# A change to a kernel

A Trainium2 kernel in raw Bass. Each change is traced through the code before it is run; then its result is given, and at the end why.

## The inputs

The reference program's inputs, by name, type and shape:

~~~text
L0_attn_x: float32 [2, 1024, 128]
L0_attn_ln_l_g: float32 [128]
L0_attn_ln_l_b: float32 [128]
L0_attn_ln_g_g: float32 [128]
L0_attn_ln_g_b: float32 [128]
L0_attn_wl_in: float32 [384, 128]
L0_attn_bl_in: float32 [384]
L0_attn_wl_out: float32 [128, 128]
L0_attn_bl_out: float32 [128]
L0_attn_wg_in: float32 [384, 128]
L0_attn_bg_in: float32 [384]
L0_attn_wg_out: float32 [128, 128]
L0_attn_bg_out: float32 [128]
L0_ffn_index_b: int32 [256]
L0_ffn_index_t: int32 [256]
L0_ffn_sw1: float32 [64, 128]
L0_ffn_sb1: float32 [64]
L0_ffn_sw2: float32 [64, 128]
L0_ffn_sb2: float32 [64]
L0_ffn_sw3: float32 [128, 64]
L0_ffn_sb3: float32 [128]
L0_ffn_s_ln_g: float32 [64]
L0_ffn_s_ln_b: float32 [64]
L0_ffn_sg_w: float32 [1, 128]
L0_ffn_sg_b: float32 [1]
L0_ffn_eg_w: float32 [8, 128]
L0_ffn_eg_b: float32 [8]
L0_ffn_exp_bias: float32 [8]
L0_ffn_ew1: float32 [8, 64, 128]
L0_ffn_eb1: float32 [8, 64]
L0_ffn_ew2: float32 [8, 64, 128]
L0_ffn_eb2: float32 [8, 64]
L0_ffn_ew3: float32 [8, 128, 64]
L0_ffn_eb3: float32 [8, 128]
L0_ffn_sel_ln_g: float32 [64]
L0_ffn_sel_ln_b: float32 [64]
L1_attn_w_q: float32 [16, 64, 128]
L1_attn_w_k: float32 [16, 64, 128]
L1_attn_w_v: float32 [16, 64, 128]
L1_attn_w_o: float32 [128, 1024]
L1_ffn_gate_w: float32 [128, 8]
L1_ffn_w1: float32 [8, 128, 512]
L1_ffn_b1: float32 [8, 512]
L1_ffn_w2: float32 [8, 512, 128]
L1_ffn_b2: float32 [8, 128]
L2_attn_ln_w: float32 [2, 128]
L2_attn_ln_b: float32 [2, 128]
L2_attn_Wk: float32 [2, 128, 128]
L2_attn_Wv: float32 [2, 128, 128]
L2_attn_Wr: float32 [2, 128, 128]
L2_attn_Wo: float32 [2, 128, 128]
L2_ffn_wg1: float32 [128, 32]
L2_ffn_bg1: float32 [32]
L2_ffn_wg2: float32 [32, 8]
L2_ffn_w_in: float32 [8, 128, 256]
L2_ffn_w_out: float32 [8, 256, 128]
L3_attn_Wq: float32 [16, 128, 8]
L3_attn_Wk: float32 [16, 128, 8]
L3_attn_Wv: float32 [16, 128, 8]
L3_attn_gn_weight: float32 [128]
L3_attn_gn_bias: float32 [128]
L3_attn_Wout: float32 [128, 128]
L3_ffn_Wg: float32 [128, 8]
L3_ffn_W1: float32 [8, 128, 256]
L3_ffn_b1: float32 [8, 256]
L3_ffn_W2: float32 [8, 256, 128]
L3_ffn_b2: float32 [8, 128]
~~~

## The kernel

This version passes the check below. Parts that the changes do not touch are left out, as marked.

~~~python
from contextlib import ExitStack
import concourse.bass as bass
from concourse import mybir
F32 = mybir.dt.float32
I32 = mybir.dt.int32
BF16 = mybir.dt.bfloat16
ALU = mybir.AluOpType
ACT = mybir.ActivationFunctionType
AX = mybir.AxisListType
P = 128
D = 128
B = 2
T = 1024
NT = B * T // P
TB = T // P
GT = 4
NG = NT // GT
GW = GT * P
NE = 8
EPS = 1e-5
class Steps:
    def __init__(self, eng, sem):
        self.eng, self.sem, self.base, self.k, self.turn, self.per = eng, sem, 0, 0, None, 0
    def done(self, ins):
        ins.then_inc(self.sem, 1)
        self.k += 1
        at = self.base + self.k
        self.eng.wait_ge(self.sem, at if self.turn is None else self.turn * self.per + at)
    def loop(self, turn, per, first=0):
        self.base, self.k, self.turn, self.per = self.base + self.k - first * per, 0, turn, per
    def end(self, end):
        assert self.k == self.per, (self.k, self.per)
        self.base, self.k, self.turn = self.base + self.per * end, 0, None
class Core:
    def __init__(self, nc, ctx):
# ... lines 36 to 43 left out
        self.ps = ctx.enter_context(nc.psum_tensor("ps", [P, 8, 512], F32))
# ... lines 45 to 57 left out
    def sb(self, name, shape, dt=F32):
        return self.ctx.enter_context(self.nc.sbuf_tensor(name, shape, dt))
    def counted(self, name, total):
        if name not in self.shared:
            self.shared[name] = [self.sem(name), 0]
        sem, start = self.shared[name]
        self.shared[name][1] += total
        return Signal(sem, start)
    def ahead(self, name):
        return Signal(self.sem(name), 1)
    def sem(self, name):
        return self.ctx.enter_context(self.nc.semaphore(name))
# ... lines 70 to 84 left out
def rsqrt(dve, st, v, y, t):
    st.done(dve.tensor_scalar(t.bitcast(I32), v.bitcast(I32), 1, None, ALU.logical_shift_right))
    st.done(dve.tensor_scalar(y.bitcast(I32), t.bitcast(I32), -1.0, float(0x5F3759DF), ALU.mult, ALU.add))
    for _ in range(3):
        st.done(dve.scalar_tensor_tensor(t, y, -0.5, y, ALU.mult, ALU.mult))
        st.done(dve.tensor_tensor(t, t, v, ALU.mult))
        st.done(dve.scalar_tensor_tensor(y, t, 1.5, y, ALU.add, ALU.mult))
# ... lines 92 to 115 left out
    def __init__(self, sem, start):
        self.sem, self.start = sem, start
    def at(self, n):
        return self.start + n
class Norm:
    def __init__(self, k, n):
        self.rows = k.counted("rows_normed", NG)
        self.turned = k.counted("turned", NG)
        self.ready = k.counted("xT_ready", NG)
def norm_vector(dve, st, k, s, inner=False, src=None, dst=None):
    src = k.x if src is None else src
    dst = k.xn if dst is None else dst
    mean, rstd = row_stats(dve, st, src, k.stat, NT, D, k.small, inner)
    for t in range(NT):
        ins = dve.tensor_scalar(dst[:, t, :], src[:, t, :], mean[:, t:t + 1], rstd[:, t:t + 1],
                                ALU.subtract, ALU.mult)
        if s is not None and t % GT == GT - 1:
            ins.then_inc(s.rows.sem, 1)
    if s is None:
        st.done(ins)
def norm_tensor(pe, k, s):
    for g in range(NG):
        pe.wait_ge(s.rows.sem, s.rows.at(g + 1))
        if g >= 2:
            pe.wait_ge(s.ready.sem, s.ready.at(g - 1))
        for j in range(GT):
            ins = pe.transpose(k.ps[:, 6 + g % 2, j * P:(j + 1) * P], k.xn[:, g * GT + j, :], k.ident[:, :])
        ins.then_inc(s.turned.sem, 1)
def norm_scalar(act, k, s, scale=None, bias=None):
    for g in range(NG):
        act.wait_ge(s.turned.sem, s.turned.at(g + 1))
        dst, src = k.xnT[:, g * GW:(g + 1) * GW], k.ps[:, 6 + g % 2, :]
        if scale is None:
            ins = act.activation(dst, src, ACT.Copy)
        else:
            ins = act.activation(dst, src, ACT.Identity, bias=bias, scale=scale)
        ins.then_inc(s.ready.sem, 1)
# ... lines 153 to 183 left out
        ins = pe.matmul(k.ps[:, 4, t * NE:(t + 1) * NE], lhs, rhs, start=True, stop=True)
# ... lines 185 to 199 left out
    nf, S = s.nf, NE * s.nf
    with pe.Fori(0, NG) as g:
        def hidden(i):
            pe.wait_ge(s.hidden.sem, s.hidden.at(g * S + i + 1))
            e, f = divmod(i, nf)
            pe.matmul(k.ps[:, i % 2, :], w.w1[:, e, f * P:(f + 1) * P], k.xnT[:, bass.ts(g, GW)],
                      start=True, stop=True).then_inc(s.hidden_mm.sem, 1)
# ... lines 207 to 219 left out
def moe_scalar(act, k, s):
# ... lines 221 to 232 left out
    if w.b2 is not None:
        for g in range(NG):
            act.wait_ge(s.combT_ps.sem, s.combT_ps.at(g + 1))
            act.activation(k.combT[:, g * GW:(g + 1) * GW], k.ps[0:NE, g, :], ACT.Copy).then_inc(s.combT.sem, 1)
    S = NE * s.nf
    with act.Fori(0, NG) as g:
# ... lines 239 to 243 left out
def moe_vector(dve, st, k, s):
# ... lines 245 to 250 left out
    R = k.route
    lg = k.ps[:, 4, 0:NT * NE].rearrange("p (t e) -> p t e", e=NE)
    m1, m2, i1, tot = (k.small[:, 8 + q, :] for q in range(4))
    def wide(v):
        return v.unsqueeze(2).broadcast_to([P, NT, NE])
    def top(src, m, mask):
        st.done(dve.tensor_reduce(m, src, AX.X, ALU.max))
        st.done(dve.tensor_tensor(R[:, 3], src, wide(m), ALU.is_equal))
        st.done(dve.scalar_tensor_tensor(R[:, 3], R[:, 3], -float(NE), k.iota8[:, :, :], ALU.mult, ALU.add))
        st.done(dve.tensor_reduce(i1, R[:, 3], AX.X, ALU.min))
        st.done(dve.tensor_tensor(mask, R[:, 3], wide(i1), ALU.is_equal))
# ... lines 262 to 278 left out
        ins = dve.memset(k.acc[:, :, :], 0.0)
    st.done(ins)
    S = NE * s.nf
# ... lines 282 to 293 left out
class Causal:
    HEADS, DH = 16, 64
    PAIRS = HEADS // 2
    SCALE = DH ** -0.5
    UNITS = [(h, qts) for g in ([(0, 3), (1, 2)], [(4,), (5,), (6,), (7,)]) for h in range(2) for qts in g]
    U = len(UNITS)
    FIRST = 4
    SHARED = {0: ("q", 0), 1: ("k", 0), 2: ("y", 1, 0), 3: ("y", 1, 1), 4: ("q", 1), 5: ("k", 1),
# ... lines 302 to 306 left out
        self.q_out = k.sem(f"{n}_q_out")
        self.kv_out = k.sem(f"{n}_kv_out")
        self.scores = k.sem(f"{n}_scores")
# ... lines 310 to 318 left out
    def views(self, k):
        q, kT, v, self.pT, self.p, self.o, self.wb, self.den, self.rden, self.nm = carve(
            k.arena, (2, B * T), (B, T), (NT, P), (2, TB, GW), (2, T), (2, GW), (2, P), (NT, 2), (NT, 2), (2, 2))
        self.q = q.rearrange("p h (b n) -> p h b n", b=B)
        self.kT = kT
        self.v = v
    def quads(self, u):
        _, qts = self.UNITS[u]
        if len(qts) == 2:
            return [(qt, 0, qt + 1, i * GW) for i, qt in enumerate(qts)]
        return [(qts[0], 0, 4, 0), (qts[0], 4, qts[0] - 3, GW)]
def causal_pool(pool, k, s):
    w = s.w
    pool.wait_ge(w.loaded, w.loads)
    pool.wait_ge(s.norm.rows.sem, s.norm.rows.at(1))
    pool.tensor_copy(s.wb[:, 0, :], w.wq[:, 0:P]).then_inc(s.slices, 1)
    pool.tensor_copy(s.wb[:, 1, :], w.wk[:, 0:P]).then_inc(s.slices, 1)
    pool.wait_ge(s.slices, 2)
    pool.memset(s.q[64:128, 0, :, :], 0.0).then_inc(s.zeroed, 1)
# ... lines 338 to 341 left out
    with pool.Fori(1, s.PAIRS) as p:
        pool.wait_ge(s.proj, p * 12 - 2)
        pool.tensor_copy(s.wb[:, 0, :], w.wq[:, bass.ts(p, P)]).then_inc(s.slices, 1)
        pool.tensor_copy(s.wb[:, 1, :], w.wk[:, bass.ts(p, P)]).then_inc(s.slices, 1)
def causal_tensor(pe, k, s):
    w, U = s.w, s.U
    norm_tensor(pe, k, s.norm)
    pe.wait_ge(s.norm.ready.sem, s.norm.ready.at(NG))
    pe.wait_ge(s.zeroed, 4)
    def project(what, g, pair, b, bank):
        at = b * T + g * GW
        if what == "v":
            for j in range(GT):
                ins = pe.matmul(k.ps[:, bank, j * P:(j + 1) * P], k.xnT[:, at + j * P:at + (j + 1) * P],
                                w.wv[:, bass.ds(pair * P, P)], start=True, stop=True)
        else:
            ins = pe.matmul(k.ps[:, bank, :], s.wb[:, "qk".index(what), :], k.xnT[:, at:at + GW],
                            start=True, stop=True)
        ins.then_inc(s.proj, 1)
    def scores(f, b, u, free):
        h, qts = s.UNITS[u]
        if free is not None:
            pe.wait_ge(s.probs, free)
        if u == 0:
            pe.wait_ge(s.q_out, 2 * f + 1)
            pe.wait_ge(s.kv_out, 4 * f + 1)
        if u == s.FIRST:
            pe.wait_ge(s.q_out, 2 * f + 2)
            pe.wait_ge(s.kv_out, 4 * f + 2)
        for i, qt in enumerate(qts):
            lhs = s.q[:, h, b, qt * P:(qt + 1) * P]
            width = (qt + 1) * P
            for c in range(0, width, GW):
                n = min(GW, width - c)
                last = c + n == width
                bank = 2 * (u % 2) + (i if len(qts) == 2 else c // GW)
                pe.matmul(k.ps[:, bank, 0:n], lhs, s.kT[:, b, c:c + n],
                          start=True, stop=not last, skip_group_check=True)
            ins = pe.matmul(k.ps[:, bank, n - P:n], k.ident_bf[:, :], k.future[:, :],
                            start=False, stop=True, skip_group_check=True)
        ins.then_inc(s.scores, 1)
    def turn(f, u, first):
        for i, (_, kt, m, at) in enumerate(s.quads(u)):
            if not (first and u == 0):
                pe.wait_ge(s.probsT, (f * U + u) * 2 + (i - 1))
            for j in range(m):
                ins = pe.transpose(k.ps[:, 4 + i, j * P:(j + 1) * P],
                                   s.p[:, u % 2, at + j * P:at + (j + 1) * P], k.ident[:, :])
            ins.then_inc(s.probsT_ps, 1)
# ... lines 391 to 404 left out
    def output(n, h, pair, first=False):
        pe.wait_ge(s.o_out, n + 1)
        if not first:
            pe.wait_ge(s.y_used, n * 2 + h)
        for j in range(GT):
            ins = pe.matmul(k.ps[:, 7, j * P:(j + 1) * P], s.o[:, h, j * P:(j + 1) * P],
                            w.wo[:, bass.ds(pair * P, P)], start=True, stop=True)
        ins.then_inc(s.y_mm, 1)
    def shared(p, b, u, first, last):
# ... lines 414 to 429 left out
        if u in (1, 5):
            pe.wait_ge(s.q_out, 2 * f + (3 if u == 1 else 4))
        if u == 4 and first:
            pe.wait_ge(s.kv_out, 4 * f + 5)
# ... lines 434 to 440 left out
    def pair(p, first=False, last=False):
        for b in range(B):
            f, begin, end = p * B + b, first and b == 0, last and b == B - 1
            for u in range(U):
                if u < U - 2:
                    scores(f, b, u + 2, f * U + (u + 1))
                elif not end:
                    scores(f + 1, 1 - b, u + 2 - U, f * U + (u + 1))
                else:
                    pe.wait_ge(s.probs, f * U + (u + 1))
# ... lines 451 to 457 left out
    pe.wait_ge(s.slices, 2)
    for bank, (what, g) in enumerate((("q", 0), ("k", 0), ("q", 1), ("k", 1), ("v", 0), ("v", 1))):
        project(what, g, 0, 0, 2 + bank)
    pe.wait_ge(s.kv_out, 4)
    pe.wait_ge(s.q_out, 2)
    scores(0, 0, 0, None)
    scores(0, 0, 1, None)
    pair(0, first=True)
    with pe.Fori(1, s.PAIRS - 1) as p:
# ... lines 467 to 472 left out
def causal_scalar(act, k, s):
    U = s.U
    norm_scalar(act, k, s.norm)
    def q_copy(f, b, g, bank):
        act.wait_ge(s.proj, 6 * f + 2 * g + 1)
        for h in range(2):
            rows = slice(64 * h, 64 * h + 64)
            ins = act.activation(s.q[rows, h, b, g * GW:(g + 1) * GW], k.ps[rows, bank, :], ACT.Copy, scale=s.SCALE)
        ins.then_inc(s.q_out, 1)
    def exp(f, b, u, first):
        h, qts = s.UNITS[u]
        act.wait_ge(s.negmax, f * U + (u + 1))
        if not (first and u < 2):
            act.wait_ge(s.probsT_ps, (f * U + u) * 2 - 2)
        src = k.ps[:, 2 * (u % 2):2 * (u % 2) + 2, :].rearrange("p a b -> p (a b)")
        for i, qt in enumerate(qts):
            cols = slice(i * GW, i * GW + (qt + 1) * P)
            ins = act.activation(s.p[:, u % 2, cols], src[:, cols], ACT.Exp, bias=s.nm[:, u % 2, i:i + 1],
                                 accum_out=s.den[:, b * TB + qt, h:h + 1])
        ins.then_inc(s.probs, 1)
    def o_copy(n, first=False):
        act.wait_ge(s.o_mm, n + 1)
        if not first:
            act.wait_ge(s.y_mm, n * 2)
        for h in range(2):
            rows = slice(64 * h, 64 * h + 64)
            ins = act.activation(s.o[rows, h, :], k.ps[rows, 6, :], ACT.Copy)
        ins.then_inc(s.o_out, 1)
    def pair(p, first=False, last=False):
        for b in range(B):
            f, begin, end = p * B + b, first and b == 0, last and b == B - 1
            for u in range(U):
                exp(f, b, u, begin)
                if u in (1, s.FIRST + 1) and not end:
                    q_copy(f + 1, 1 - b, u // s.FIRST, 7)
                if u == 2 and not begin:
                    o_copy(f * 2 - 1)
                if u == s.FIRST + 2:
                    o_copy(f * 2, first=begin)
# ... lines 512 to 518 left out
def causal_vector(dve, st, k, s):
    U = s.U
    norm_vector(dve, st, k, s.norm)
    st.done(dve.memset(k.acc[:, :, :], 0.0))
    def kv_copy(what, f, b, g, bank):
        dve.wait_ge(s.proj, 6 * f + (2 * g + 2 if what == "k" else 5 + g))
        if what == "k":
            ins = dve.tensor_copy(s.kT[:, b, g * GW:(g + 1) * GW], k.ps[:, bank, :])
        else:
            tiles = b * TB + g * GT
            ins = dve.tensor_copy(s.v[:, tiles:tiles + GT, :], k.ps[:, bank, :].rearrange("p (j d) -> p j d", d=P))
        ins.then_inc(s.kv_out, 1)
    def negmax(f, u):
        _, qts = s.UNITS[u]
        dve.wait_ge(s.scores, f * U + (u + 1))
        src = k.ps[:, 2 * (u % 2):2 * (u % 2) + 2, :].rearrange("p a b -> p (a b)")
        for i, qt in enumerate(qts):
            ins = dve.tensor_reduce(s.nm[:, u % 2, i:i + 1], src[:, i * GW:i * GW + (qt + 1) * P], AX.X, ALU.max,
                                    negate=True)
        ins.then_inc(s.negmax, 1)
    def weights_out(f, u):
        h, _ = s.UNITS[u]
        for i, (qt, a, m, _) in enumerate(s.quads(u)):
            j = qt % GT
            dve.wait_ge(s.probsT_ps, (f * U + u) * 2 + (i + 1))
            dve.tensor_copy(s.pT[:, h, a:a + m, j * P:(j + 1) * P],
                            k.ps[:, 4 + i, 0:m * P].rearrange("p (i q) -> p i q", q=P)).then_inc(s.probsT, 1)
    def add(n, tiles, h, first=False):
        if h == 0:
            st.done(dve.reciprocal(s.rden[:, tiles:tiles + GT, :], s.den[:, tiles:tiles + GT, :]))
        dve.wait_ge(s.y_mm, n * 2 + (h + 1))
        if not (first and h == 0):
            dve.wait_ge(s.y_used, n * 2 + h)
        for j in range(GT):
            acc = k.acc[:, tiles + j, :]
            ins = dve.scalar_tensor_tensor(acc, k.ps[:, 7, j * P:(j + 1) * P],
                                           s.rden[:, tiles + j, h:h + 1], acc, ALU.mult, ALU.add)
        ins.then_inc(s.y_used, 1)
    def pair(p, first=False, last=False):
        for b in range(B):
            f, begin, end = p * B + b, first and b == 0, last and b == B - 1
            for u in range(U):
# ... lines 561 to 571 left out
                weights_out(f, u)
    for bank, what, g in ((3, "k", 0), (5, "k", 1), (6, "v", 0), (7, "v", 1)):
        kv_copy(what, 0, 0, g, bank)
    negmax(0, 0)
    negmax(0, 1)
# ... lines 577 to 587 left out
class Mix:
    LAYERS, DECAY = 2, 0.95
    def __init__(self, k, n, w):
        self.norm = Norm(k, n)
        self.w = w
        self.norms = [self.norm, Norm(k, f"{n}b")]
        self.kvr = k.sem(f"{n}_kvr")
        self.k_out = k.sem(f"{n}_k_out")
        self.kv = k.sem(f"{n}_kv")
        self.y = k.sem(f"{n}_y")
        self.o_mm = k.sem(f"{n}_o_mm")
        self.o_used = k.sem(f"{n}_o_used")
        self.h, self.kk, self.r, self.states, self.prod, self.decay = carve(
            k.arena, (NT, D), (NT * P,), (NT * P,), (NT * P,), (NT * P,), (T,))
# ... lines 602 to 626 left out
def mix_scalar(act, k, s):
    w = s.w
    act.wait_ge(w.loaded, w.loads)
    for i in range(s.LAYERS):
        norm_scalar(act, k, s.norms[i], scale=w.ln[:, 0, i:i + 1], bias=w.ln[:, 1, i:i + 1])
        for g in range(NG):
            act.wait_ge(s.kvr, i * NG + g + 1)
            if i:
                act.wait_ge(s.y, B)
            cols = slice(g * GW, (g + 1) * GW)
            act.activation(s.r[:, cols], k.ps[:, 3 * (g % 2) + 2, :], ACT.Sigmoid)
            act.activation(s.kk[:, cols], k.ps[:, 3 * (g % 2), :], ACT.Copy).then_inc(s.k_out, 1)
def mix_vector(dve, st, k, s):
    norm_vector(dve, st, k, None, dst=s.h)
    st.done(dve.memset(s.decay[:, :], s.DECAY))
    for i in range(s.LAYERS):
        norm_vector(dve, st, k, s.norms[i], src=s.h)
        for g in range(NG):
            n = i * NG + g
            dve.wait_ge(s.k_out, n + 1)
            cols = slice(g * GW, (g + 1) * GW)
            dve.scalar_tensor_tensor(s.kk[:, cols], s.kk[:, cols], 1.0 - s.DECAY, k.ps[:, 3 * (g % 2) + 1, :],
                                     ALU.mult, ALU.mult).then_inc(s.kv, 1)
            if g % (NG // B) == NG // B - 1:
                b = g // (NG // B)
                cols = slice(b * T, (b + 1) * T)
                dve.wait_ge(s.kv, n + 1)
                st.done(dve.tensor_tensor_scan(s.states[:, cols], s.decay[:, :], s.kk[:, cols], 0.0,
                                               ALU.mult, ALU.add))
                if i:
                    dve.wait_ge(s.o_mm, NG)
                dve.tensor_tensor(s.prod[:, cols], s.states[:, cols], s.r[:, cols], ALU.mult).then_inc(s.y, 1)
        for g in range(NG):
            n = i * NG + g
            dve.wait_ge(s.o_mm, n + 1)
            h = s.h[:, g * GT:(g + 1) * GT, :]
            ins = dve.tensor_tensor(h, k.ps[:, 6 + g % 2, :].rearrange("p (j d) -> p j d", d=D), h, ALU.add)
            ins.then_inc(s.o_used, 1)
        dve.wait_ge(s.o_used, (i + 1) * NG)
    st.done(dve.tensor_tensor(k.x[:, :, :], s.h[:, :, :], k.x[:, :, :], ALU.add))
class Retention:
    HEADS, DH = 16, 8
    R = HEADS // 4
    def __init__(self, k, n, w):
        self.norm, self.w = Norm(k, n), w
        self.xl_ready = k.sem(f"{n}_xl")
        self.proj = k.sem(f"{n}_proj")
        self.q_plain = k.sem(f"{n}_q_plain")
        self.q_out = k.sem(f"{n}_q_out")
        self.kv_out = k.sem(f"{n}_kv_out")
        self.scores = k.sem(f"{n}_scores")
        self.decayed = k.ahead(f"{n}_decayed")
        self.outer = k.sem(f"{n}_outer")
        self.state = k.sem(f"{n}_state")
        self.o_mm = k.ahead(f"{n}_o_mm")
        self.o_out = k.ahead(f"{n}_o_out")
        self.sums = k.sem(f"{n}_sums")
        self.averages = k.sem(f"{n}_averages")
        self.normed = k.sem(f"{n}_normed")
        self.y_mm = k.sem(f"{n}_y_mm")
        self.y_used = k.sem(f"{n}_y_used")
        (self.qm, self.oT, self.v, self.kd, self.S, self.KV, self.gs, self.gr) = carve(
            k.arena, (self.HEADS, GW), (self.R, NT * P), (GT, P), (GT, P), (self.R, P), (P,), (10, NT),
            (NT, 6))
        self.qT, self.kT, self.xl, self.qd = carve(k.xn.rearrange("p a b -> p (a b)"), (GW,), (GW,), (GW,), (GW,))
        self.pT = k.acc.rearrange("p t d -> p (t d)").rearrange("p (h l) -> p h l", l=P)
def retention_pool(pool, k, s):
    with pool.Fori(0, NG) as g:
        pool.wait_ge(s.norm.ready.sem, s.norm.ready.at(NG))
        pool.wait_ge(s.o_mm.sem, s.o_mm.at(GT * g))
        pool.tensor_copy(s.xl, k.xnT[:, bass.ts(g, GW)]).then_inc(s.xl_ready, 1)
def retention_tensor(pe, k, s):
    pe.sem_inc(s.o_mm.sem, 1)
    w = s.w
    pe.wait_ge(w.loaded, w.loads)
    norm_tensor(pe, k, s.norm)
    R = s.R
    with pe.Fori(0, NG) as g:
        pe.wait_ge(s.xl_ready, g + 1)
        pe.wait_ge(s.decayed.sem, s.decayed.at(g * GT * R))
        pe.matmul(k.ps[:, 0, :], w.wq[:, :], s.xl, start=True, stop=True)
        pe.matmul(k.ps[:, 1, :], w.wk[:, :], s.xl, start=True, stop=True)
        for bank, rhs in ((2, w.wk), (3, w.wv)):
            for j in range(GT):
                ins = pe.matmul(k.ps[:, bank, j * P:(j + 1) * P], s.xl[:, j * P:(j + 1) * P], rhs[:, :],
                                start=True, stop=True)
        ins.then_inc(s.proj, 1)
        def scores(c):
            for r in range(R):
                if c:
                    pe.wait_ge(s.decayed.sem, s.decayed.at((g * GT + c - 1) * R + r + 1))
                pe.matmul(k.ps[:, r, :], s.kT[:, c * P:(c + 1) * P], s.qm[:, 4 * r:4 * r + 4, c * P:(c + 1) * P],
                          start=True, stop=True).then_inc(s.scores, 1)
        pe.wait_ge(s.q_out, g + 1)
        pe.wait_ge(s.kv_out, g + 1)
        scores(0)
        for c in range(GT):
            n = g * GT + c
            if c + 1 < GT:
                scores(c + 1)
            pe.wait_ge(s.state, n + 1)
            pe.wait_ge(s.o_out.sem, s.o_out.at(n))
            for r in range(R):
                pe.matmul(k.ps[:, 4, r * P:(r + 1) * P], s.S[:, r, :], s.qd[:, c * P:(c + 1) * P],
                          start=(r == 0), stop=False, skip_group_check=True)
            pe.wait_ge(s.state, n + 1)
            pe.matmul(k.ps[:, 5, 0:P], s.kd[:, c, :], s.v[:, c, :], start=True, stop=True).then_inc(s.outer, 1)
            for r in range(R):
                pe.wait_ge(s.decayed.sem, s.decayed.at(n * R + r + 1))
                for q in range(4):
                    h = 4 * r + q
                    ins = pe.matmul(k.ps[32 * q:32 * q + 8, 4, r * P:(r + 1) * P], s.v[:, c, 8 * h:8 * h + 8],
                                    s.pT[:, h, :], start=False, stop=True, tile_position=(0, 32 * q),
                                    skip_group_check=True)
            ins.then_inc(s.o_mm.sem, 1)
    for i in range(2):
        pe.wait_ge(s.sums, i + 1)
        pe.matmul(k.ps[:, 5, i * 8:i * 8 + 8], w.average[:, :], s.gs[:, i, 0:8],
                  start=True, stop=True).then_inc(s.averages, 1)
    for g in range(NG):
        pe.wait_ge(s.normed, g // (NG // B) + 1)
        if g >= 2:
            pe.wait_ge(s.y_used, g - 1)
        for j in range(GT):
            t = g * GT + j
            for r in range(R):
                ins = pe.matmul(k.ps[:, 6 + g % 2, j * P:(j + 1) * P], s.oT[:, r, t * P:(t + 1) * P], w.wo[:, r, :],
                                start=(r == 0), stop=(r == R - 1), skip_group_check=True)
        ins.then_inc(s.y_mm, 1)
def retention_scalar(act, k, s):
    act.sem_inc(s.o_out.sem, 1)
    w = s.w
    act.wait_ge(w.loaded, w.loads)
    norm_scalar(act, k, s.norm)
    with act.Fori(0, NG) as g:
        act.wait_ge(s.proj, g + 1)
        act.activation(s.qT, k.ps[:, 0, :], ACT.Copy).then_inc(s.q_plain, 1)
        act.wait_ge(s.q_plain, g + 1)
        for h in range(s.HEADS):
            ins = act.activation(s.qm[:, h, :], s.qT, ACT.Copy, scale=w.rows[:, h:h + 1])
        ins.then_inc(s.q_out, 1)
        for c in range(GT):
            act.wait_ge(s.o_mm.sem, s.o_mm.at(g * GT + c + 1))
            act.activation(s.oT[:, :, bass.ds(g * GW + c * P, P)],
                           k.ps[:, 4, :].rearrange("p (r l) -> p r l", l=P), ACT.Copy).then_inc(s.o_out.sem, 1)
def retention_vector(dve, st, k, s):
    dve.sem_inc(s.decayed.sem, 1)
    w = s.w
    R = s.R
    dve.wait_ge(w.loaded, w.loads)
    norm_vector(dve, st, k, s.norm)
    st.done(dve.memset(s.S[:, :, :], 0.0))
    live = s.S.rearrange("p r (c z) -> p (r c) z", z=32)[:, :, 0:s.DH]
    with dve.Fori(0, NG) as g:
        st.loop(g, GT + 1)
        dve.wait_ge(s.proj, g + 1)
        dve.tensor_copy(s.kT, k.ps[:, 1, :])
        dve.tensor_copy(s.v[:, :, :], k.ps[:, 3, :].rearrange("p (j d) -> p j d", d=P))
        dve.tensor_tensor(s.kd[:, :, :], k.ps[:, 2, :].rearrange("p (j d) -> p j d", d=P),
                          w.kdec[:, :].unsqueeze(1).broadcast_to([P, GT, P]), ALU.mult)
        dve.wait_ge(s.q_plain, g + 1)
        dve.tensor_tensor(s.qd.rearrange("p (j d) -> p j d", d=P),
                          s.qT.rearrange("p (j d) -> p j d", d=P),
                          w.qdec[:, :].unsqueeze(1).broadcast_to([P, GT, P]), ALU.mult).then_inc(s.kv_out, 1)
        dve.tensor_scalar(live, live, w.keep[:, bass.ds(g, 1)], None, ALU.mult).then_inc(s.state, 1)
        for c in range(GT):
            n = g * GT + c
            for r in range(R):
                dve.wait_ge(s.scores, n * R + r + 1)
                dve.wait_ge(s.o_mm.sem, s.o_mm.at(n))
                dve.tensor_tensor(s.pT[:, 4 * r:4 * r + 4, :].rearrange("p (a b) l -> p a b l", b=2),
                                  k.ps[:, r, :].rearrange("p (a b l) -> p a b l", b=2, l=P),
                                  w.decay[:, 2 * r:2 * r + 2, :].unsqueeze(2).broadcast_to([P, 2, 2, P]),
                                  ALU.mult).then_inc(s.decayed.sem, 1)
            dve.wait_ge(s.outer, n + 1)
            st.done(dve.tensor_tensor(s.KV, k.ps[:, 5, 0:P], w.block[:, :], ALU.mult))
            if c + 1 < GT:
                dve.wait_ge(s.state, n + 1)
                dve.scalar_tensor_tensor(live, live, w.gC[:, 0:1], s.KV.rearrange("p (h e) -> p h e", e=s.DH),
                                         ALU.mult, ALU.add).then_inc(s.state, 1)
            else:
                dve.wait_ge(s.state, n + 1)
                st.done(dve.scalar_tensor_tensor(live, live, w.gC[:, 0:1], s.KV.rearrange("p (h e) -> p h e", e=s.DH),
                                                 ALU.mult, ALU.add))
    st.end(NG)
    dve.wait_ge(s.o_out.sem, s.o_out.at(NG * GT))
    for r in range(R):
        for g in range(NG):
            ins = dve.bn_stats(s.gr[:, r * NG + g, :], s.oT[:, r, g * GW:(g + 1) * GW])
    st.done(ins)
    G = s.gs
    parts = s.gr.rearrange("p (q g) (o c) -> p q (g o) c", g=2, c=3)
    mean, var, dm = G[:, 0, 0:8], G[:, 1, 0:8], G[:, 2, 0:8]
    d4 = G[:, 3:5, 0:NT].rearrange("p a b -> p (a b)").rearrange("p (q c) -> p q c", c=4)
    st.done(dve.tensor_reduce(dm, parts[:, :, :, 1], AX.X, ALU.add))
    st.done(dve.tensor_scalar(mean, dm, 0.25, None, ALU.mult))
    dve.engine_nop().then_inc(s.sums, 1)
    st.done(dve.tensor_tensor(d4, parts[:, :, :, 1], mean.unsqueeze(2).broadcast_to([P, 8, 4]), ALU.subtract))
    st.done(dve.tensor_tensor(d4, d4, d4, ALU.mult))
    st.done(dve.tensor_reduce(G[:, 5, 0:8], d4, AX.X, ALU.add))
    st.done(dve.tensor_reduce(G[:, 6, 0:8], parts[:, :, :, 2], AX.X, ALU.add))
    st.done(dve.tensor_scalar(G[:, 6, 0:8], G[:, 6, 0:8], 1.0 / T, None, ALU.mult))
    st.done(dve.scalar_tensor_tensor(G[:, 6, 0:8], G[:, 5, 0:8], 0.25, G[:, 6, 0:8], ALU.mult, ALU.add))
    dve.wait_ge(s.averages, 1)
    st.done(dve.tensor_copy(G[:, 7, 0:8], k.ps[:, 5, 0:8]))
    st.done(dve.tensor_tensor(dm, mean, G[:, 7, 0:8], ALU.subtract))
# ... lines 833 to 837 left out
    rsqrt(dve, st, G[:, 5, 0:8], G[:, 6, 0:8], G[:, 8, 0:8])
    wt, bs = (w.gn[:, i, :].unsqueeze(2).broadcast_to([P, R, B]) for i in range(2))
    sc = G[:, 8, 0:8].rearrange("p (r b) -> p r b", b=B)
    sh = G[:, 9, 0:8].rearrange("p (r b) -> p r b", b=B)
# ... lines 842 to 856 left out
class L0Moe:
    H, M = 64, 256
    MT = M // P
# ... lines 860 to 885 left out
def prepare_tensor(pe, k, w):
    pe.wait_ge(w.prep, 1)
    pe.matmul(k.ps[:, 0, 0:D], w.sb_rows[0:64, :], w.sw3[0:64, :], start=True, stop=True)
    for q in range(NE // 2):
        ins = pe.matmul(k.ps[0:NE, 1, 0:D], w.bsel[:, q, :], w.ew3[:, q, :], start=(q == 0), stop=(q == NE // 2 - 1))
    ins.then_inc(w.prep_mm, 1)
# ... lines 892 to 906 left out
def l0moe_pool(pool, k, s):
    w = s.w
    pool.wait_ge(s.norm.rows.sem, s.norm.rows.at(1))
    for t in range(NT):
        pool.tensor_scalar(s.hot[:, t, :], w.number[:, :], w.tokens[:, t:t + 1], None, ALU.is_equal)\
            .then_inc(s.onehot.sem, 1)
    for m in range(s.MT):
        pool.iota(s.hotT[:, m, :], pattern=[[1, NT * P]], base=0, channel_multiplier=0,
                  allow_small_or_imprecise_dtypes=True).then_inc(s.onehot.sem, 1)
        pool.wait_ge(s.onehot.sem, s.onehot.at(NT + 2 * m + 1))
        pool.tensor_scalar(s.hotT[:, m, :], s.hotT[:, m, :], w.numberc[:, m:m + 1], None, ALU.is_equal)\
            .then_inc(s.onehot.sem, 1)
def l0moe_tensor(pe, k, s):
    w = s.w
    norm_tensor(pe, k, s.norm)
    for g in range(NG):
# ... lines 923 to 927 left out
        ins.then_inc(s.u_mm.sem, 1)
    pe.wait_ge(s.norm.rows.sem, s.norm.rows.at(NG))
    for t in range(NT):
        pe.wait_ge(s.onehot.sem, s.onehot.at(t + 1))
        ins = pe.matmul(k.ps[:, 4, 0:s.M], k.xn[:, t, :], s.hot[:, t, :], start=(t == 0), stop=(t == NT - 1))
# ... lines 933 to 940 left out
        ins = pe.matmul(k.ps[:, 5, m * 9:m * 9 + 9], s.xmT[:, m * P:(m + 1) * P], w.score[:, :],
                        start=True, stop=True)
    ins.then_inc(s.m_mm.sem, 1)
    def turn(src, n):
        for q in range(2):
            for j in range(4):
                i = 4 * q + j
                ins = pe.transpose(k.ps[:, 6 + q, j * P:(j + 1) * P],
                                   src[:, 2 * i:2 * i + 2, :].rearrange("p a b -> p (a b)"), k.ident[:, :])
            ins.then_inc(s.zT_ps.sem, 1)
# ... lines 951 to 955 left out
    for q in range(2):
        for t in range(8 * q, 8 * q + 8):
            j = t % 8 // 2
            rows = slice(64 * (t % 2), 64 * (t % 2) + 64)
            ins = pe.matmul(k.ps[:, 2 * (t % 2) + q, j * P:(j + 1) * P], s.zTs[rows, (t // 2) * P:(t // 2 + 1) * P],
                            w.sw3g[rows, :], start=True, stop=True)
        ins.then_inc(s.s_mm.sem, 1)
    pe.wait_ge(s.z.sem, s.z.at(2))
    turn(s.z_sb, 2)
    for m in range(s.MT):
        ins = pe.transpose(k.ps[0:NE, 4, m * P:(m + 1) * P], s.rt[:, 8 + m, 0:NE], k.ident[:, :])
# ... lines 967 to 973 left out
        ins = pe.matmul(k.ps[:, 5, m * P:(m + 1) * P], s.cT[0:NE, m * P:(m + 1) * P], w.B3[:, :],
                        start=False, stop=True)
# ... lines 976 to 985 left out
def l0moe_scalar(act, k, s):
    norm_scalar(act, k, s.norm)
    act.wait_ge(s.gathered.sem, s.gathered.at(1))
    act.activation(s.xmT, k.ps[:, 4, 0:s.M], ACT.Copy).then_inc(s.xm.sem, 1)
    act.wait_ge(s.u_out.sem, s.u_out.at(NG))
    act.activation(s.s[:, :, :], s.u[:, :, 0:s.H], ACT.Silu).then_inc(s.silu.sem, 1)
# ... lines 992 to 994 left out
    for q in range(2):
        act.wait_ge(s.zT_ps.sem, s.zT_ps.at(q + 1))
        act.activation(s.zTs[:, q * 512:(q + 1) * 512], k.ps[:, 6 + q, :], ACT.Copy).then_inc(s.zT.sem, 1)
    act.activation(s.rt[:, 1, :], s.rt[:, 0, :], ACT.Sigmoid).then_inc(s.sig.sem, 1)
    act.wait_ge(s.pre.sem, s.pre.at(1))
    act.activation(s.mix[:, 2, :], s.mix[:, 1, :], ACT.Exp).then_inc(s.sig.sem, 1)
    act.activation(s.mix[:, 3, :], s.mix[:, 1, :], ACT.Exp, scale=-1.0).then_inc(s.sig.sem, 1)
    act.wait_ge(s.s_mm.sem, s.s_mm.at(2))
    for q in range(2):
        act.wait_ge(s.zT_ps.sem, s.zT_ps.at(q + 3))
        act.activation(s.zTs[:, q * 512:(q + 1) * 512], k.ps[:, 6 + q, :], ACT.Copy).then_inc(s.zT.sem, 1)
    act.wait_ge(s.zT_ps.sem, s.zT_ps.at(5))
    act.activation(s.cT[0:NE, :], k.ps[0:NE, 4, 0:s.M], ACT.Copy).then_inc(s.zT.sem, 1)
def l0moe_vector(dve, st, k, s):
    w = s.w
    norm_vector(dve, st, k, s.norm)
    for g in range(NG):
        dve.wait_ge(s.u_mm.sem, s.u_mm.at(g + 1))
        dve.tensor_tensor(s.u[:, g * GT:(g + 1) * GT, :], k.ps[:, g, :].rearrange("p (j d) -> p j d", d=P),
                          w.ub[:, :].unsqueeze(1).broadcast_to([P, GT, P]), ALU.add).then_inc(s.u_out.sem, 1)
    dve.wait_ge(s.m_mm.sem, s.m_mm.at(1))
    for m in range(s.MT):
        dve.tensor_tensor(s.um[:, 8 * m:8 * m + 8, :].rearrange("p a b -> p (a b)"),
                          k.ps[:, 2 * m:2 * m + 2, :].rearrange("p a b -> p (a b)"), w.eb12[:, :], ALU.add)
    dve.tensor_tensor(s.rt[:, 0, :].rearrange("p (m e) -> p m e", e=9),
                      k.ps[:, 5, 0:18].rearrange("p (m e) -> p m e", e=9),
                      w.score_b[:, :].unsqueeze(1).broadcast_to([P, s.MT, 9]), ALU.add).then_inc(s.m_out.sem, 1)
    def hidden(n, u):
        dve.wait_ge(s.silu.sem, s.silu.at(n + 1))
        if n == 1:
            dve.wait_ge(s.zT_ps.sem, s.zT_ps.at(2))
        st.done(dve.tensor_tensor(s.z_sb[:, :, :], s.s[:, :, :], u[:, :, s.H:], ALU.mult))
        mean, rstd = row_stats(dve, st, s.z_sb, k.stat, NT, s.H, k.small)
        for i in range(NT):
            ins = dve.tensor_scalar(s.z_sb[:, i, :], s.z_sb[:, i, :], mean[:, i:i + 1], rstd[:, i:i + 1],
                                    ALU.subtract, ALU.mult)
        return ins
    hidden(0, s.u).then_inc(s.z.sem, 1)
    MT, R = s.MT, s.rt
    dve.wait_ge(s.sig.sem, s.sig.at(1))
    def by_e(row, lo=0, n=NE):
        return R[:, row, :].rearrange("p (m e) -> p m e", e=9)[:, :, lo:lo + n]
    def wide(v, n=NE):
        return v.unsqueeze(2).broadcast_to([P, MT, n])
    best, diff, ea, eb, w0, w1 = (s.mix[:, i, :] for i in range(6))
    st.done(dve.tensor_tensor(by_e(2), by_e(1, 1), w.exp_b[:, :].unsqueeze(1).broadcast_to([P, MT, NE]), ALU.add))
    st.done(dve.tensor_reduce(best, by_e(2), AX.X, ALU.max))
    st.done(dve.tensor_tensor(by_e(3), by_e(2), wide(best), ALU.is_equal))
# ... lines 1043 to 1056 left out
    for m in range(MT):
        z = s.z_sb[:, 8 * m:8 * m + 8, :]
        ins = dve.tensor_tensor(z, z, R[:, 8 + m, 0:NE].unsqueeze(2).broadcast_to([P, NE, s.H]), ALU.mult)
    ins.then_inc(s.z.sem, 1)
    for q in range(2):
        dve.wait_ge(s.s_mm.sem, s.s_mm.at(q + 1))
        for odd in range(2):
            dve.tensor_tensor(s.so[:, 8 * q + odd:8 * q + 8:2, :],
                              k.ps[:, 2 * odd + q, :].rearrange("p (j d) -> p j d", d=P),
                              w.b3[:, :].unsqueeze(1).broadcast_to([P, GT, P]), ALU.add).then_inc(s.s_out.sem, 1)
    dve.tensor_scalar(s.scat[:, :, P], w0, -1.0, None, ALU.add)
    dve.memset(s.scat[:, :, P + 1], 1.0)
# ... lines 1069 to 1073 left out
    def pairs(v):
        return v.rearrange("p (a b) -> p a b", b=2)
# ... lines 1076 to 1086 left out
        ins = dve.scalar_tensor_tensor(k.x[:, t, :], s.so[:, t, :], f[:, t:t + 1], k.x[:, t, :], ALU.mult, ALU.add)
    st.done(ins)
class Full:
    HEADS, DH = 16, 8
    ROWS = 9 * DH
    MAX_ROW = 96
    QH = T // GW
    RING, SLOTS, PHASES = 3, 4, HEADS * B
    TURNS = PHASES // SLOTS
    MAXIMA = TB * QH
    STEP = MAXIMA + 1
    LOADS, MAX_LOADS = 2 * 3 + 1, 3
    def __init__(self, k, n, w):
        self.norm, self.w, self.n = Norm(k, n), w, n
        self.qk_mm = k.sem(f"{n}_qk_mm")
        self.q_out = k.sem(f"{n}_q_out")
# ... lines 1103 to 1116 left out
        self.scores = k.sem(f"{n}_scores")
# ... lines 1118 to 1138 left out
        self.dram = [k.nc.dram_tensor(f"{n}_parts_{c}", [3, P, NT * P], BF16, kind="Internal").ap() for c in "qk"]
# ... lines 1140 to 1144 left out
    def item(self, t, q, i, alone=False):
        at = (4 if not alone else 0) if i is None else i + (i >= 4 and q != -2)
        if t is None:
            number = at + (self.MAXIMA if q == -1 else 0)
            return number, number % self.RING, number - self.RING + 1
        place = self.STEP * q + at
        number = t * (self.STEP * self.SLOTS) + (self.MAXIMA + self.STEP + place)
        return number, place % self.RING, number - (self.RING - 1 if place >= self.RING else (1, 1, 1)[place])
def full_sync(sp, k, s):
# ... lines 1154 to 1161 left out
    def load(slot, head, b):
        sp.dma_start(s.stack[s.MAX_ROW:s.MAX_ROW + 3, slot, 0, :], s.stack[s.MAX_ROW + 3:s.MAX_ROW + 6, slot, 0, :])\
            .then_inc(s.stacked[slot], 16)
        for i in range(3):
            rows = s.stack[3 * i * s.DH:3 * (i + 1) * s.DH, slot, :, :]
            channels = s.dram[0][i, bass.ds(head * s.DH, s.DH), b * T:(b + 1) * T]
            sp.dma_start(rows[:, 0, :], channels.unsqueeze(0).broadcast_to([3, s.DH, T])).then_inc(s.stacked[slot], 16)
            sp.dma_start(rows[:, 1, :], s.dram[1][:, bass.ds(head * s.DH, s.DH), b * T:(b + 1) * T])\
                .then_inc(s.stacked[slot], 16)
    def max_rows(n, slot):
        sp.wait_ge(s.max_parts, n + 1)
        for i in range(3):
            sp.dma_start(s.stack[s.MAX_ROW + i:s.MAX_ROW + i + 1, slot, 0, :], s.nmT[0:TB, slot % 2, i, :])\
                .then_inc(s.stacked[slot], 16)
    def turn(t, last=False):
        for q in range(s.SLOTS):
            if not (last and q == s.SLOTS - 1):
                max_rows(t * s.SLOTS + (q + 1), (q + 1) % s.SLOTS)
            if not last:
                sp.wait_ge(s.scores, t * (s.SLOTS * TB) + (q + 1) * TB)
                load(q, (t + 1) * (s.SLOTS // B) + q // B, q % B)
    for q in range(s.SLOTS):
# ... lines 1184 to 1188 left out
def full_pool(pool, k, s):
    pool.wait_ge(s.w.loaded, s.w.loads)
    pool.wait_ge(s.norm.rows.sem, s.norm.rows.at(NG))
    pool.tensor_tensor(k.x[:, :, :], k.x[:, :, :], s.w.bo[:, :].unsqueeze(1).broadcast_to([P, NT, D]), ALU.add)\
        .then_inc(s.biased, 1)
# ... lines 1194 to 1201 left out
    def turn(t, first=False):
        for q in range(s.SLOTS):
            if not (first and q < 2):
                pool.wait_ge(s.values, t * (s.SLOTS * TB // 2) + (q - 1) * (TB // 2))
            b = q % B
            pool.tensor_copy(s.vs[:, q % 2, :, 0:s.DH],
                             s.v[:, b * TB:(b + 1) * TB, bass.ds(t * (s.SLOTS // B * s.DH) + q // B * s.DH, s.DH)])\
                .then_inc(s.vg, 1)
# ... lines 1210 to 1212 left out
def full_tensor(pe, k, s):
# ... lines 1214 to 1216 left out
    for c in range(2):
        for g in range(NG):
            pe.wait_ge(s.norm.ready.sem, s.norm.ready.at(g + 1))
            if c:
                pe.wait_ge(s.q_out, g + 1)
            pe.matmul(k.ps[:, g, :], w.wg[:, c, :], k.xnT[:, g * GW:(g + 1) * GW], start=True, stop=True)\
                .then_inc(s.qk_mm, 1)
    for g in range(NG):
        pe.wait_ge(s.q_out, NG + g + 1)
        for j in range(GT):
            t = g * GT + j
# ... lines 1228 to 1232 left out
        ins = pe.matmul(k.ps[:, 4, 4 * c:4 * c + 4], w.wl[:, c, :], s.xl, start=True, stop=True)
# ... lines 1234 to 1239 left out
    def by_query(t, q, i, slot, laps):
        _, bank, free = s.item(t, q, i)
        qt, half = divmod(i, s.QH)
        if i == 0:
            pe.wait_ge(s.stacked[slot], laps * lap + 16 * s.LOADS)
        if t is not None or free > 0:
            pe.wait_ge(s.ring_free, free)
        pe.matmul(k.ps[:, bank, :], s.stack[:, slot, 0, qt * P:(qt + 1) * P],
                  s.stack[:, slot, 1, half * GW:(half + 1) * GW], start=True, stop=True).then_inc(s.ring_full, 1)
    def turn_max(t, q, n, alone=False):
        _, bank, free = s.item(t, q, None, alone)
        pe.wait_ge(s.negmax, n + 1)
        pe.wait_ge(s.ring_free, free)
        pe.transpose(k.ps[0:TB, bank, 0:P], s.nm, k.ident[:, :]).then_inc(s.ring_full, 1)
    def by_key(n, kt, slot, laps, first):
        if kt == 0:
            pe.wait_ge(s.stacked[slot], laps * lap + lap)
        if not (first and kt < 2):
            pe.wait_ge(s.probs, n * TB + (kt - 1))
        for h in range(s.QH):
            ins = pe.matmul(k.ps[:, 3 + 2 * (kt % 2) + h, :], s.stack[:, slot, 1, kt * P:(kt + 1) * P],
                            s.stack[:, slot, 0, h * GW:(h + 1) * GW], start=True, stop=True)
        ins.then_inc(s.scores, 1)
    def values(n, m, place, first=False):
        if m == 0:
# ... lines 1265 to 1276 left out
    def by_token(n):
        pe.wait_ge(s.o_out, n + 1)
        for j in range(GT):
            ins = pe.transpose(k.ps[:, 7, j * P:(j + 1) * P], s.o[:, j * P:(j + 1) * P], k.ident[:, :])
        ins.then_inc(s.oT_mm, 1)
# ... lines 1282 to 1330 left out
def full_scalar(act, k, s):
    w = s.w
    act.wait_ge(w.loaded, w.loads)
    for g in range(NG):
# ... lines 1335 to 1341 left out
        act.activation(k.xnT[:, g * GW:(g + 1) * GW], k.ps[:, 6 + g % 2, :], ACT.Identity,
                       bias=w.cols[:, 1:2], scale=w.cols[:, 0:1]).then_inc(s.norm.ready.sem, 1)
    act.wait_ge(s.biased_q, 1)
    for c in range(2):
        for g in range(NG):
            act.wait_ge(s.qk_mm, c * NG + g + 1)
            act.activation((s.q32, s.k32)[c][:, g * GW:(g + 1) * GW], k.ps[:, g, :], ACT.Identity,
                           bias=(w.scaled[:, 0:1], w.cols[:, 5:6])[c], scale=(s.DH ** -0.5, 1.0)[c])\
                .then_inc(s.q_out, 1)
    act.wait_ge(s.local_mm, 1)
    for c in range(3):
        ins = act.activation(s.qkv[:, c, :], k.ps[:, 4, 4 * c:4 * c + 4], ACT.Identity,
                             bias=(w.scaled[:, 1:2], w.cols[:, 8:9], w.cols[:, 9:10])[c],
                             scale=(s.DH ** -0.5, 1.0, 1.0)[c])
# ... lines 1356 to 1358 left out
    def o_copy(n, first=False):
        act.wait_ge(s.values, n * (TB // 2) + TB // 2)
        if not first:
            act.wait_ge(s.oT_mm, n)
        act.activation(s.o, k.ps[:, 7, :], ACT.Copy).then_inc(s.o_out, 1)
    def turn(t, first=False):
        for q in range(s.SLOTS):
            n = t * s.SLOTS + q
            begin = first and q == 0
            for kt in range(TB):
                if kt == 3 and not begin:
                    o_copy(n - 1, first=first and q == 1)
                act.wait_ge(s.scores, n * TB + (kt + 1))
                if not begin:
                    act.wait_ge(s.values, n * (TB // 2) + (kt // 2 + 1 - TB // 2))
# ... lines 1374 to 1384 left out
def full_vector(dve, st, k, s):
# ... lines 1386 to 1390 left out
    for c, src in enumerate((s.q32, s.k32)):
        dve.wait_ge(s.q_out, (c + 1) * NG)
        a, b_, c_ = (s.split[:, c, i, :] for i in range(3))
        st.done(dve.tensor_copy(a, src))
# ... lines 1395 to 1402 left out
    def bij(row):
        return s.loc[:, row, :].rearrange("p (b i j) -> p b i j", b=B, i=2)
    def by_query(c):
        return s.qkv[:, c, :].rearrange("p (b i) -> p b i", b=B).unsqueeze(3).broadcast_to([P, B, 2, 2])
    def by_key(c):
        return s.qkv[:, c, :].rearrange("p (b i) -> p b i", b=B).unsqueeze(2).broadcast_to([P, B, 2, 2])
# ... lines 1409 to 1414 left out
    st.done(dve.tensor_reduce(top, bij(1), AX.X, ALU.max))
    dve.tensor_tensor(bij(2), bij(1), top.unsqueeze(3).broadcast_to([P, B, 2, 2]), ALU.subtract).then_inc(s.local, 1)
    dve.wait_ge(s.local_act, 3)
    st.done(dve.tensor_reduce(tot, bij(3), AX.X, ALU.add))
# ... lines 1419 to 1426 left out
    def piece(t, q, i, place):
        number, bank, _ = s.item(t, q, i)
        qt, half = divmod(i, s.QH)
        dve.wait_ge(s.ring_full, number + 1)
        dve.tensor_reduce(s.nm2[:, place, qt, half:half + 1], k.ps[:, bank, :], AX.X, ALU.max, negate=True)\
            .then_inc(s.ring_free, 1)
    def both_halves(done, turned, place):
        dve.wait_ge(s.ring_free, done)
        if turned is not None:
            dve.wait_ge(s.ring_full, turned)
        dve.tensor_reduce(s.nm, s.nm2[:, place, :, :], AX.X, ALU.min).then_inc(s.negmax, 1)
    def max_parts(t, q, n, place, alone=False):
        number, bank, _ = s.item(t, q, None, alone)
# ... lines 1440 to 1445 left out
        st.done(dve.tensor_copy(a, k.ps[0:TB, bank, 0:P]))
        dve.tensor_tensor(r, k.ps[0:TB, bank, 0:P], a, ALU.subtract).then_inc(s.ring_free, 1)
        dve.wait_ge(s.ring_free, number + 1)
        st.done(dve.tensor_copy(b, r))
        dve.tensor_tensor(c, r, b, ALU.subtract).then_inc(s.max_parts, 1)
    def normalize(n, head, b, first=False):
        dve.wait_ge(s.oT_mm, n + 1)
        if not first:
            dve.wait_ge(s.normalized, n)
        dve.tensor_reduce(s.sums[:, :, :].rearrange("p (h j) e -> p j h e", h=s.QH),
                          k.ps[:, 7, :].rearrange("p (j h o z) -> p j h z o", j=GT, h=s.QH, o=2)[:, :, :, 0:s.DH + 1, :],
                          AX.X, ALU.add).then_inc(s.oT_used, 1)
        dve.wait_ge(s.oT_used, n + 1)
        st.done(dve.reciprocal(s.rsum[:, :], s.sums[:, :, s.DH]))
        dve.tensor_tensor(s.acc[:, b * TB:(b + 1) * TB, bass.ds(head * s.DH, s.DH)], s.sums[:, :, 0:s.DH],
                          s.rsum[:, :].unsqueeze(2).broadcast_to([P, TB, s.DH]), ALU.mult).then_inc(s.normalized, 1)
    def turn(t, first=False, last=False):
        for q in range(s.SLOTS):
# ... lines 1464 to 1504 left out
    def __init__(self, k, name):
        self.k, self.name, self.loads = k, name, 0
        self.loaded = k.sem(f"{name}_loaded")
        self.b1 = self.b2 = None
    def load(self, eng, dst, src):
        eng.dma_start(dst, src).then_inc(self.loaded, 16)
        self.loads += 16
def moe_weights(k, name, nf, h, b1, b2, gate, area=None):
    w = Weights(k, name)
    F = nf * P
# ... lines 1515 to 1537 left out
        A1.wq, A1.wk, A1.wv, A1.wo = (k.sb(f"l1a_{m}", [P, Causal.HEADS * Causal.DH]) for m in ("wq", "wk", "wv", "wo"))
# ... lines 1539 to 1713 left out
def layout(a):
    import numpy as np
    out = {"x": a["L0_attn_x"]}
    def mixture(n, w1, w2, b1=None, b2=None):
        e, d, f = w1.shape
        out[f"{n}_w1"] = w1.transpose(1, 0, 2)
        out[f"{n}_w2"] = w2.reshape(e, f // P, P, d).transpose(2, 0, 1, 3)
        if b1 is not None:
            out[f"{n}_b1"] = b1.reshape(e * f // P, P).T
            out[f"{n}_b2"] = b2
# ... lines 1724 to 1726 left out
    wq, wk, wv, wo = a["L1_attn_w_q"], a["L1_attn_w_k"], a["L1_attn_w_v"], a["L1_attn_w_o"]
# ... lines 1728 to 1735 left out
    heads, dh = 16, 8
    def by_quadrant(v):
        z = np.zeros((4, 32, 4, v.shape[1]), v.dtype)
        z[:, :dh] = v.reshape(4, 4, dh, -1).transpose(1, 2, 0, 3)
        return z.reshape(P, 4, -1)
# ... lines 1741 to 1747 left out
    rows = np.repeat(gamma, dh)
# ... lines 1749 to 1759 left out
    def both(first, second):
        return np.concatenate([first, second], axis=-1)
# ... lines 1762 to 1773 left out
    out["l0_ln"] = np.stack([np.tile(a[f"L0_ffn_{n}"], 2) for n in ("s_ln_g", "s_ln_b", "sel_ln_g", "sel_ln_b")], axis=1)
# ... lines 1775 to 1789 left out
PLAN = ("l0ffn", "l0attn", "l0ffn", "l1ffn", "l1attn", "l1ffn", "l2ffn", "l2attn", "l2ffn", "l3ffn", "l3attn", "l3ffn")
def kernel(**inputs):
# ... lines 1792 to 1795 left out
    arrays, ins = {}, {}
    for name, a in layout({n: np.asarray(v) for n, v in inputs.items()}).items():
        a = np.ascontiguousarray(a)
        arrays[f"in_{name}"] = a
        ins[name] = nc.dram_tensor(f"in_{name}", a.shape, mybir.dt.from_np(a.dtype), kind="ExternalInput").ap()
    out = nc.dram_tensor("out_x", (B, T, D), F32, kind="ExternalOutput").ap()
# ... lines 1802 to 1805 left out
~~~

## The check

Each version is built for the chip and then run in the instruction-level simulator with its race detector on. The run must end, and the outputs must be finite and agree with the reference within bounds. A version can fail by a data race, a semaphore race, a deadlock, NaN or inf, wrong values, a read of memory that it has not written, or a refusal by the build. The simulator fills memory that was never written with NaN and refuses most reads of bytes that still belong to an earlier tile.

## Change 1, to the kernel above

~~~diff
--- before.py
+++ after.py
@@ -672,6 +672,7 @@
         self.xl_ready = k.sem(f"{n}_xl")
         self.proj = k.sem(f"{n}_proj")
         self.q_plain = k.sem(f"{n}_q_plain")
+        self.masked = k.sem(f"{n}_masked")
         self.q_out = k.sem(f"{n}_q_out")
         self.kv_out = k.sem(f"{n}_kv_out")
         self.scores = k.sem(f"{n}_scores")
@@ -706,20 +707,23 @@
         pe.wait_ge(s.decayed.sem, s.decayed.at(g * GT * R))
         pe.matmul(k.ps[:, 0, :], w.wq[:, :], s.xl, start=True, stop=True)
         pe.matmul(k.ps[:, 1, :], w.wk[:, :], s.xl, start=True, stop=True)
-        for bank, rhs in ((2, w.wk), (3, w.wv)):
+        for bank, rhs in ((6, w.wk), (7, w.wv)):
             for j in range(GT):
                 ins = pe.matmul(k.ps[:, bank, j * P:(j + 1) * P], s.xl[:, j * P:(j + 1) * P], rhs[:, :],
                                 start=True, stop=True)
         ins.then_inc(s.proj, 1)
         def scores(c):
             for r in range(R):
+                if c == 0 and r < 2:
+                    pe.wait_ge(s.masked, g * 2 + r + 1)
+                if c == 0 and r >= 2:
+                    pe.wait_ge(s.q_out, g * 2 + r - 1)
                 if c:
                     pe.wait_ge(s.decayed.sem, s.decayed.at((g * GT + c - 1) * R + r + 1))
                 pe.matmul(k.ps[:, r, :], s.kT[:, c * P:(c + 1) * P], s.qm[:, 4 * r:4 * r + 4, c * P:(c + 1) * P],
                           start=True, stop=True).then_inc(s.scores, 1)
-        pe.wait_ge(s.q_out, g + 1)
+        scores(0)
         pe.wait_ge(s.kv_out, g + 1)
-        scores(0)
         for c in range(GT):
             n = g * GT + c
             if c + 1 < GT:
@@ -762,9 +766,10 @@
         act.wait_ge(s.proj, g + 1)
         act.activation(s.qT, k.ps[:, 0, :], ACT.Copy).then_inc(s.q_plain, 1)
         act.wait_ge(s.q_plain, g + 1)
-        for h in range(s.HEADS):
-            ins = act.activation(s.qm[:, h, :], s.qT, ACT.Copy, scale=w.rows[:, h:h + 1])
-        ins.then_inc(s.q_out, 1)
+        for r in range(2, s.R):
+            for h in range(4 * r, 4 * r + 4):
+                ins = act.activation(s.qm[:, h, :], s.qT, ACT.Copy, scale=w.rows[:, h:h + 1])
+            ins.then_inc(s.q_out, 1)
         for c in range(GT):
             act.wait_ge(s.o_mm.sem, s.o_mm.at(g * GT + c + 1))
             act.activation(s.oT[:, :, bass.ds(g * GW + c * P, P)],
@@ -781,10 +786,14 @@
         st.loop(g, GT + 1)
         dve.wait_ge(s.proj, g + 1)
         dve.tensor_copy(s.kT, k.ps[:, 1, :])
-        dve.tensor_copy(s.v[:, :, :], k.ps[:, 3, :].rearrange("p (j d) -> p j d", d=P))
-        dve.tensor_tensor(s.kd[:, :, :], k.ps[:, 2, :].rearrange("p (j d) -> p j d", d=P),
+        dve.wait_ge(s.q_plain, g + 1)
+        for r in range(2):
+            heads = slice(4 * r, 4 * r + 4)
+            dve.tensor_tensor(s.qm[:, heads, :], s.qT.unsqueeze(1).broadcast_to([P, 4, GW]),
+                              w.rows[:, heads].unsqueeze(2).broadcast_to([P, 4, GW]), ALU.mult).then_inc(s.masked, 1)
+        dve.tensor_copy(s.v[:, :, :], k.ps[:, 7, :].rearrange("p (j d) -> p j d", d=P))
+        dve.tensor_tensor(s.kd[:, :, :], k.ps[:, 6, :].rearrange("p (j d) -> p j d", d=P),
                           w.kdec[:, :].unsqueeze(1).broadcast_to([P, GT, P]), ALU.mult)
-        dve.wait_ge(s.q_plain, g + 1)
         dve.tensor_tensor(s.qd.rearrange("p (j d) -> p j d", d=P),
                           s.qT.rearrange("p (j d) -> p j d", d=P),
                           w.qdec[:, :].unsqueeze(1).broadcast_to([P, GT, P]), ALU.mult).then_inc(s.kv_out, 1)
~~~

### Trace

1. Diff by hunk.
   - Retention.__init__: a new semaphore `masked`.
   - retention_tensor: the k and v token projections move from banks 2 and 3 to 6 and 7. `scores(0)` now waits per r, on `masked` for r = 0, 1 and on `q_out` for r = 2, 3. `scores(0)` moves ahead of the `kv_out` wait, and the single `q_out` wait goes.
   - retention_scalar: ACT writes only heads 8 to 15 of `qm`, and increments `q_out` twice per group.
   - retention_vector: the `q_plain` wait moves up. DVE writes heads 0 to 7 of `qm` with two `masked` increments. `v` is read from bank 7 and `kd` from bank 6.

2. Counts for the semaphores. DVE gives two `masked` increments per group. PE waits `g * 2 + r + 1`: 1 and 2 at g=0, 3 and 4 at g=1, 7 and 8 at g=3 (NG = 16/4 = 4). ACT loops `range(2, s.R)` with R=4 and so gives two `q_out` increments. PE waits `g * 2 + r - 1`: 1 and 2 at g=0, 5 and 6 at g=2, 7 and 8 at g=3. Each semaphore has one incrementing engine, and each wait equals the number of increments owed at that point. No other increment can satisfy one of them.

3. Does `scores(0)` read `kT` before it is written, now that `kv_out` is waited later? DVE issues `dve.tensor_copy(s.kT, k.ps[:, 1, :])` first, then the two masked products. The Trainium skill's PSUM page states that the VectorE queue is strict FIFO, and that a semaphore update attached to an engine instruction fires on its completion. `masked` at g*2+1 therefore comes after the `kT` copy. PE passes that wait at r=0, ahead of r=2 and r=3, so all four matmuls have `kT`. Closed.

4. Is each quarter of `qm` ready? r=0 reads heads 0..3, written by the first masked product; r=1 reads 4..7, by the second; r=2 reads 8..11, by ACT's first four; r=3 reads 12..15. ACT's increment sits on the last head of each four on a FIFO queue. For c=1..3 the same heads are read at other columns, and every product spans all GW columns. Heads 0..15 are covered with no gap and no overlap between the two writers.

5. Can `scores(0)` overwrite a bank still being read? Bank 0 is read by ACT into `qT`, with `then_inc(s.q_plain, 1)`. DVE waits `q_plain` g+1 before the masked product, so `masked` carries that read's completion to PE. Bank 1's reader is the `kT` copy, ahead of `masked`. Banks 2 and 3 no longer hold projections, and their last readers are the decay products of the former group, covered by `s.decayed.at(g * GT * R)` at the head of PE's loop: 16 products per group, at(16)=17 with the advance of one. This is the point on which the reordering depends: with banks 2 and 3 still holding k and v, r=2 would have met their DVE reads, and the move to 6 and 7 removes that.

6. Are banks 6 and 7 free? norm_tensor uses them through `6 + g % 2`, read by ACT, which increments `ready`. Pool's first `xl` copy waits `s.norm.ready.at(NG)`, and PE's projections wait `xl_ready` 1. All four ACT reads are done by then. At g=1 the earlier readers are DVE's `v` and `kd` reads; these precede that group's 16 `decayed` increments on the same FIFO, and PE waits for all 16. After the loop the output matmuls use 6 and 7 again, behind `s.normed`; lines of retention_vector around 842-856 that raise it are left out. The group's own `kv_out` wait already puts the last 6 and 7 reads before any later PE instruction. No PSUM collision follows.

7. Write-after-read on `qm` and `qT`. For g=1 DVE waits `proj` 2. That increment is on a matmul issued after all of group 0's scores, and the TensorE page says matmuls start and complete in program order, so PE's reads of `qm` are over before DVE or ACT overwrites. ACT's rewrite of `qT` also waits `proj` 2, which follows `decayed` of group 0, which follows DVE's masked and `qd` reads. The new reader is covered along the same chain.

8. Is the first DVE write to `qm` in the arena safe against the previous stage? It follows `proj` 1, which carries PE's earlier program, ACT's `ready`, and Pool's `xl_ready`. DVE's own earlier work on those bytes is covered by the same wait, since PE has waited for DVE's `s.norm.rows` increments in norm_tensor. ACT's former write sat behind the same `proj` wait.

9. Could the engines block? DVE now waits `q_plain` earlier, but ACT raises it from `proj` alone. PE waits `masked`, then `q_out`, then `kv_out`; DVE reaches `kv_out` with no wait on `scores`, and ACT reaches both `q_out` increments before its `o_mm` waits. No cycle.

10. Operands. `s.qT.unsqueeze(1).broadcast_to([P, 4, GW])`, `w.rows[:, heads].unsqueeze(2)` widened to [P,4,GW], and output [P,4,GW] agree. All are SBUF, full partitions, two inputs. `w.rows` was indexed `[:, h:h + 1]` by ACT after only `w.loaded`, and DVE waits `dve.wait_ge(w.loaded, w.loads)` before its loop. The product equals Copy with a per-head scale. No `st.done` was added, so GT + 1 = 5 per trip still holds: four KV and one final update.

11. `v`, `kd` and `qd` are first read by PE after `scores(0)`, at the bank 4 and 5 matmuls, still behind `pe.wait_ge(s.kv_out, g + 1)`. `masked` takes one more hardware semaphore; the total over the kernel rests on left-out lines and gives no sign of overflow.

12. Forecast: no fault was found. The riskiest new access is PE's write of banks 0 and 1 before `kv_out`, closed by the `q_plain` wait and the `kT` copy that both come ahead of the `masked` increment. The version is expected to pass.

Verdict before the run: it passes the check (chance of passing: 91 in 100).

### Result

The version passed the check.

## Why change 1 passed

A near version failed with a data race:

~~~text
PsumBankConflict: PSUM bank conflict (core 0): PE WRITE(ps) and the earlier DVE READ(ps) both use PSUM bank 2, partitions 0-31, and nothing orders them: the earlier instruction is DVE instruction #3611 and engine PE is only synchronized with DVE instructions through #3609.
Prior Instruction I-13246 : DVE TensorTensor out=[dt.float32@arena_set+16896:[[19840, 128], [1, 512]]] in=[dt.float32@ps_set+1024:[[4096, 128], [1, 512]], dt.float32@l1_w2_set+2048:[[4096, 128], [0, 4], [1, 128]]] op=AluOpType.mult 
[cut]
~~~

From that version to this one:

~~~diff
--- before.py
+++ after.py
@@ -708,5 +708,5 @@
         pe.matmul(k.ps[:, 0, :], w.wq[:, :], s.xl, start=True, stop=True)
         pe.matmul(k.ps[:, 1, :], w.wk[:, :], s.xl, start=True, stop=True)
-        for bank, rhs in ((2, w.wk), (3, w.wv)):
+        for bank, rhs in ((6, w.wk), (7, w.wv)):
             for j in range(GT):
                 ins = pe.matmul(k.ps[:, bank, j * P:(j + 1) * P], s.xl[:, j * P:(j + 1) * P], rhs[:, :],
@@ -792,6 +792,6 @@
             dve.tensor_tensor(s.qm[:, heads, :], s.qT.unsqueeze(1).broadcast_to([P, 4, GW]),
                               w.rows[:, heads].unsqueeze(2).broadcast_to([P, 4, GW]), ALU.mult).then_inc(s.masked, 1)
-        dve.tensor_copy(s.v[:, :, :], k.ps[:, 3, :].rearrange("p (j d) -> p j d", d=P))
-        dve.tensor_tensor(s.kd[:, :, :], k.ps[:, 2, :].rearrange("p (j d) -> p j d", d=P),
+        dve.tensor_copy(s.v[:, :, :], k.ps[:, 7, :].rearrange("p (j d) -> p j d", d=P))
+        dve.tensor_tensor(s.kd[:, :, :], k.ps[:, 6, :].rearrange("p (j d) -> p j d", d=P),
                           w.kdec[:, :].unsqueeze(1).broadcast_to([P, GT, P]), ALU.mult)
         dve.tensor_tensor(s.qd.rearrange("p (j d) -> p j d", d=P),
~~~

The easiest place to break is `scores(0)`, which now runs ahead of `pe.wait_ge(s.kv_out, g + 1)`. At r = 2 it writes bank 2, having passed only `masked` and `q_out`. `for bank, rhs in ((6, w.wk), (7, w.wv)):` keeps this right: the late DVE reads for `v` and `kd` are then in banks 7 and 6. Banks 0 and 1 are also covered: `q_plain` and the `kT` copy both precede the `masked` increments.

The near version differs only in those bank numbers. Its message names a DVE TensorTensor reading `ps_set+1024`, which is 2 × 512 fp32, bank 2, with a second input broadcast `[0, 4]`: the `kd` product with `w.kdec`. That is #3611, and PE is synchronized only through #3609. In program order `v` is one before `kd`, so #3609 is likely the second masked product. The PE write is likely the r = 2 score matmul. In the kernel before the change, `kv_out` was waited before `scores(0)`, which protected bank 2.

The deciding rule, from the message and the PSUM page, is that two engines' accesses to one bank and quadrant need an order.

The trace in hindsight. The forecast was right. Step 5 decided it: it said that with banks 2 and 3 still holding k and v, r=2 "would have met their DVE reads", which the near run's bank 2 conflict confirms.

Recounts agree: `masked` waits 7 and 8 at g=3, `q_out` 5 and 6 at g=2, `decayed` at(16)=17, and five `st.done` per trip.

Step 12 named banks 0 and 1 as riskiest, while the near run broke on bank 2. Step 6 noted the left-out lines for `normed` but closed banks 6 and 7 by the `kv_out` wait; step 11 rested on left-out lines for the semaphore total, which the pass settles for this build. Step 3's order of `kT` before `masked` is accepted by the checker; a chip run of it is not run.

To carry over. When matmuls move ahead of a wait, list every PSUM bank they write and check that each bank's last reader is covered by the waits that remain, or that the data now lies in another bank.
